# A change to a kernel

A Trainium2 kernel in raw Bass. Each change is traced through the code before it is run; then its result is given, and at the end why.

## The inputs

The reference program's inputs, by name, type and shape:

~~~text
x: float32 [8, 128, 512]
ctx_4096: float32 [8, 128, 512]
g_xattn: float32 [1]
g_ffn: float32 [1]
L0_ffn_gate_qweight: int32 [64, 1376]
L0_ffn_gate_scales: float32 [4, 1376]
L0_ffn_gate_qzeros: int32 [4, 172]
L0_ffn_gate_g_idx: int32 [512]
L0_ffn_up_qweight: int32 [64, 1376]
L0_ffn_up_scales: float32 [4, 1376]
L0_ffn_up_qzeros: int32 [4, 172]
L0_ffn_up_g_idx: int32 [512]
L0_ffn_down_qweight: int32 [172, 512]
L0_ffn_down_scales: float32 [10, 512]
L0_ffn_down_qzeros: int32 [10, 64]
L0_ffn_down_g_idx: int32 [1376]
~~~

## The kernel

This version passes the check below. Parts that the changes do not touch are left out, as marked.

~~~python
from contextlib import ExitStack
import concourse.bass as bass
from concourse import mybir
from concourse.alu_op_type import AluOpType as ALU
ACT = mybir.ActivationFunctionType
F32 = mybir.dt.float32
F16 = mybir.dt.float16
BF16 = mybir.dt.bfloat16
I32 = mybir.dt.int32
U8 = mybir.dt.uint8
AX_X = mybir.AxisListType.X
ABSMAX = bass.bass_isa.ReduceOp.absmax
P = 128
# ... lines 14 to 18 left out
def at(start, size=1):
    return bass.ds(start, size)
# ... lines 21 to 23 left out
def wait_if(eng, semaphore, value):
    if not isinstance(value, int) or value > 0:
        eng.wait_ge(semaphore, value)
def run_first(eng, body):
    body(0, 0)
    body(1, 1)
    with eng.Fori(1, 4) as j:
        for u in range(2):
            body(2 * j + u, u)
    for i in range(8, 11):
        body(i, i % 2)
def run_second(eng, body):
    with eng.Fori(0, 5) as j:
        for u in range(2):
            body(2 * j + u, u)
    body(10, 0)
def flamingo_gated_block(nc, x, ctx_in, g_xattn, g_ffn, gate_q, gate_s, gate_z, gate_i,
                         up_q, up_s, up_z, up_i, down_q, down_s, down_z, down_i, out):
    B, S, D = x.shape
    INTER = gate_q.shape[1]
    GI, GD = gate_s.shape[0], down_s.shape[0]
    KT = D // P
    NT = -(-INTER // P)
    NPAD = NT * P
    HALF = B * S // 2
    BH = HALF // S
    LASTK = INTER - (NT - 1) * P
    TABLE = 2 * NPAD + D
    SCALE = float(S) ** -0.5
    assert S == P and D == 512 and HALF == 512 and KT == 4 and NT == 11 and GD <= 32
    with ExitStack() as stack:
        def sb(name, shape, dt):
            return stack.enter_context(nc.sbuf_tensor(name, shape, dt))
        def sem(name):
            return stack.enter_context(nc.semaphore(name))
        EARLY = B * D + 4 * 2 * D
        shared = sb("shared", [P, EARLY + TABLE], F32)
        ctx_sb = shared[:, 0:B * D].rearrange("p (b d) -> p b d", b=B)
        early = [shared[:, (B + 2 * n) * D:(B + 2 * n + 2) * D].rearrange("p (u d) -> p u d", u=2) for n in range(4)]
        query, ctxT, queryT, normed = early
        scale_rows = shared[:, EARLY:EARLY + TABLE]
        hidden = shared[:, 0:NT * B * S].bitcast(F16).rearrange("p (a i m) -> p a i m", a=2, i=NT)
        h_hi, h_lo = hidden[:, 0], hidden[:, 1]
        x_sb = sb("x_sb", [P, B, D], F32)
        nT_hi = sb("nT_hi", [P, KT, B * S], F16)
        nT_lo = sb("nT_lo", [P, KT, B * S], F16)
        qw = sb("qw", [P, 2, NPAD], I32)
        qd = sb("qd", [P, NT, D], I32)
# ... lines 72 to 87 stand in the diff
        h_f32 = work[:, 8 * D:10 * D].rearrange("p (u n) -> p u n", u=2)
        probs = sb("probs", [P, 2, P], F32)
# ... lines 90 to 96 stand in the diff
        top = sb("top", [P, 8], F32)
        top2 = sb("top2", [P, 16], F32)
        exp2 = top2[:, 0:3]
        inv2 = top2[:, 3:6]
        c_w = top2[:, 6:9]
        kappa = top2[:, 9:10]
        silu_scale = top2[:, 10:11]
        tau_a = top2[:, 11:12]
        tau = top2[:, 12:13]
        stats = sb("stats", [P, 2, B, 6], F32)
# ... lines 107 to 112 stand in the diff
        queryT_ps = [psum[:, 2], psum[:, 3]]
        score_ps = psum[:, 4, 0:P]
        value_ps = psum[:, 5]
        nT_ps = [psum[:, 6], psum[:, 7]]
        s_ps, z_ps = psum[:, 0:2], psum[:, 2:4]
        gate_ps = [psum[:, 4], psum[:, 5]]
        up_ps = [psum[:, 6], psum[:, 7]]
# ... lines 120 to 130 stand in the diff
        inv_made, probs_made, valued, x2_made = sem("inv_made"), sem("probs_made"), sem("valued"), sem("x2_made")
        n_turned, n_hi_made, n_lo_made = sem("n_turned"), sem("n_hi_made"), sem("n_lo_made")
        split_step, zeros_step, zeros_made = sem("split_step"), sem("zeros_step"), sem("zeros_made")
        idx_step, onehot_made = sem("idx_step"), sem("onehot_made")
        qw_unpacked, qd_unpacked = sem("qw_unpacked"), sem("qd_unpacked")
        own_top, all_top, scalar_step, scalars_made, tanh_made = (sem(n) for n in ("own_top", "all_top", "scalar_step", "scalars_made", "tanh_made"))
        gathered, diff_made, w_formed, w_hi_made, w_lo_made = (sem(n) for n in ("gathered", "diff_made", "w_formed", "w_hi_made", "w_lo_made"))
        acc_ready, silu_made, h_formed, h_hi_made, h_lo_made = (sem(n) for n in ("acc_ready", "silu_made", "h_formed", "h_hi_made", "h_lo_made"))
        down_ready, out_formed, stored = sem("down_ready"), sem("out_formed"), sem("stored")
# ... lines 140 to 164 stand in the diff
            sp.wait_ge(stored, 16 * B)
        @block.gpsimd
# ... lines 167 to 172 stand in the diff
                               pattern=[[-1, P]], channel_multiplier=1).then_inc(ident_made, 1)
# ... lines 174 to 207 stand in the diff
                                   w_hi[:, at(i), :, :].rearrange("p a t n -> p (a t n)"), ALU.subtract).then_inc(w_lo_made, 1)
            def low_w_down(i, u):
                pool.wait_ge(w_hi_made, NT + i + 1)
                pool.tensor_tensor(flat(wd[:, at(i), 1]), w_f32[:, u, 0:D], flat(wd[:, at(i), 0]), ALU.subtract).then_inc(w_lo_made, 1)
            def low_h(half, i, u):
                n = half * NT + i
                pool.wait_ge(h_hi_made, n + 1)
                pool.tensor_tensor(flat(h_lo[:, at(i), half * HALF:(half + 1) * HALF]), h_f32[:, u, :],
                                   flat(h_hi[:, at(i), half * HALF:(half + 1) * HALF]), ALU.subtract).then_inc(h_lo_made, 1)
            def first_half(i, u):
                if not isinstance(i, int) or i + 2 < NT:
                    low_w_gate_up(i + 2, u)
                low_h(0, i, u)
            def second_half(i, u):
                low_w_down(i, u ^ 1)
                low_h(1, i, u ^ 1)
            low_w_gate_up(0, 0)
            low_w_gate_up(1, 1)
            run_first(pool, first_half)
            run_second(pool, second_half)
        @block.vector
        def _(dve):
            def ln_stats(ln, b):
                n = mv_count[ln, b]
                if ln == 0:
                    dve.wait_ge(x_in[b], 16)
                else:
                    dve.wait_ge(x2_made, b + 1)
# ... lines 236 to 247 stand in the diff
                dve.wait_ge(max_made, b + 1)
                dve.tensor_scalar(smax[:, 1, b:b + 1], smax[:, 0, b:b + 1], SCALE, None, ALU.mult).then_inc(bias_made, 1)
            def normalise(b):
                dve.wait_ge(exp_made, b + 1)
                dve.reciprocal(smax[:, 3, b:b + 1], smax[:, 2, b:b + 1]).then_inc(inv_made, 1)
                dve.wait_ge(inv_made, b + 1)
                dve.tensor_scalar(probs[:, b % 2, :], probs[:, b % 2, :], smax[:, 3, b:b + 1], None, ALU.mult).then_inc(probs_made, 1)
            def residual(b):
                dve.wait_ge(valued, b + 1)
                if b == 0:
                    dve.wait_ge(tanh_made, 1)
# ... lines 259 to 287 stand in the diff
                for n, (lo, hi) in enumerate(((0, a), (a, bb), (bb, bb + GD * D // P))):
                    dve.tensor_reduce(top[:, n:n + 1], scale_flat[:, lo:hi], AX_X, ALU.max,
                                      apply_absolute_value=True).then_inc(own_top, 1)
            def scalars():
                dve.wait_ge(all_top, 1)
                dve.tensor_scalar(top[:, 3:6], top[:, 3:6], FLOOR, None, ALU.max).then_inc(scalar_step, 1)
                dve.wait_ge(scalar_step, 1)
                dve.tensor_scalar(exp2.bitcast(I32), top[:, 3:6].bitcast(I32), 0x7F800000, None, ALU.bitwise_and).then_inc(scalar_step, 1)
                dve.wait_ge(scalar_step, 2)
                dve.reciprocal(inv2, exp2).then_inc(scalar_step, 1)
                dve.wait_ge(scalar_step, 3)
                dve.tensor_scalar(c_w, inv2, 2.0 ** WBITS, None, ALU.mult).then_inc(scalars_made, 1)
                dve.tensor_scalar(kappa, inv2[:, 0:1], 2.0 ** KBITS, None, ALU.mult).then_inc(scalars_made, 1)
                dve.tensor_scalar(silu_scale, exp2[:, 0:1], 2.0 ** -(XBITS + WBITS), None, ALU.mult).then_inc(scalars_made, 1)
                dve.scalar_tensor_tensor(out=tau_a, in0=exp2[:, 0:1], scalar=2.0 ** -(XBITS + 2 * WBITS + KBITS), in1=exp2[:, 1:2],
                                         op0=ALU.mult, op1=ALU.mult).then_inc(scalar_step, 1)
                dve.wait_ge(scalar_step, 4)
                dve.wait_ge(tanh_made, 1)
                dve.scalar_tensor_tensor(out=tau, in0=tau_a, scalar=exp2[:, 2:3], in1=tanhs[:, 1:2],
                                         op0=ALU.mult, op1=ALU.mult).then_inc(scalars_made, 1)
            def unpack_gate_up():
                dve.wait_ge(qw_in, 64)
                dve.wait_ge(rows_cleared, 3)
                dve.tensor_scalar(qw[0:64, :, :], qw[0:64, :, :], 0x0F0F0F0F, None, ALU.bitwise_and).then_inc(qw_unpacked, 1)
                dve.tensor_scalar(qw[64:P, :, :], qw[64:P, :, :], 4, 0x0F0F0F0F, ALU.logical_shift_right, ALU.bitwise_and).then_inc(qw_unpacked, 1)
            def zeros():
                dve.wait_ge(zeros_in, 48)
                zb = zq[:, :].bitcast(U8)
# ... lines 316 to 375 stand in the diff
                for tb in range(2):
                    nib = qw[:, tb, :].bitcast(U8)
                    dve.tensor_tensor(diff[:, tb * D:(tb + 1) * D].rearrange("p (t n) -> p t n", t=KT),
                                      nib.rearrange("p (n t) -> p t n", t=KT)[:, :, at(i * P, P)], z_ps[:, tb, :].rearrange("p (t n) -> p t n", t=KT),
                                      ALU.subtract).then_inc(diff_made, 1)
                for tb in range(2):
                    dve.wait_ge(diff_made, 2 * i + tb + 1)
                    wait_if(dve, w_lo_made, i - 1)
                    dve.scalar_tensor_tensor(out=w_f32[:, u, tb * D:(tb + 1) * D], in0=diff[:, tb * D:(tb + 1) * D], scalar=c_w[:, tb:tb + 1],
                                             in1=s_ps[:, tb, :], op0=ALU.mult, op1=ALU.mult).then_inc(w_formed, 1)
            def dequant_down(i, u):
                dve.wait_ge(gathered, NT + i + 1)
                dve.wait_ge(w_formed, 2 * NT + i)
                dve.tensor_tensor(diff[:, 0:D], flat(qd[:, at(i), :]), zd_ps, ALU.subtract).then_inc(diff_made, 1)
                dve.wait_ge(diff_made, 2 * NT + i + 1)
                dve.wait_ge(w_lo_made, NT + i - 1)
                dve.scalar_tensor_tensor(out=w_f32[:, u, 0:D], in0=diff[:, 0:D], scalar=c_w[:, 2:3], in1=sd_ps,
                                         op0=ALU.mult, op1=ALU.mult).then_inc(w_formed, 1)
            def form_hidden(n, u):
                dve.wait_ge(silu_made, n + 1)
                wait_if(dve, h_lo_made, n - 1)
                dve.scalar_tensor_tensor(out=h_f32[:, u, :], in0=silu[:, u, :], scalar=kappa, in1=up_ps[u],
                                         op0=ALU.mult, op1=ALU.mult).then_inc(h_formed, 1)
# ... lines 399 to 411 stand in the diff
            dve.wait_ge(qd_in, 16 * NT)
            dve.tensor_scalar(qd[:, :, :], qd[:, :, :], lane[:, 2:3], lane[:, 3:4], ALU.logical_shift_right, ALU.bitwise_and).then_inc(qd_unpacked, 1)
            dve.wait_ge(qd_unpacked, 1)
            run_second(dve, second_half)
            with dve.Fori(0, B) as m:
                dve.wait_ge(down_ready, m + 1)
                row = flat(x_sb[:, at(m), :])
                dve.scalar_tensor_tensor(out=row, in0=flat(psum[:, at(m), :]), scalar=tau, in1=row,
# ... lines 420 to 450 stand in the diff
                    act.wait_ge(valued, b - 1)
                act.activation(probs[:, b % 2, :], score_ps, ACT.Exp, bias=smax[:, 1, b:b + 1], scale=SCALE,
                               accum_out=smax[:, 2, b:b + 1]).then_inc(exp_made, 1)
            def n_high(b):
# ... lines 455 to 468 stand in the diff
            def high_w_down(i, u):
                act.wait_ge(w_formed, 2 * NT + i + 1)
                act.activation(flat(wd[:, at(i), 0]), w_f32[:, u, 0:D], ACT.Copy).then_inc(w_hi_made, 1)
            def gate_silu(n, u):
                act.wait_ge(acc_ready, n + 1)
                wait_if(act, h_formed, n - 1)
                act.activation(silu[:, u, :], gate_ps[u], ACT.Silu, scale=silu_scale).then_inc(silu_made, 1)
            def high_h(half, i, u):
                act.wait_ge(h_formed, half * NT + i + 1)
                act.activation(flat(h_hi[:, at(i), half * HALF:(half + 1) * HALF]), h_f32[:, u, :], ACT.Copy).then_inc(h_hi_made, 1)
            def first_half(i, u):
                if not isinstance(i, int) or i + 2 < NT:
                    high_w_gate_up(i + 2, u)
                gate_silu(i, u)
                high_h(0, i, u)
            def second_half(i, u):
                high_w_down(i, u ^ 1)
                gate_silu(NT + i, u ^ 1)
                high_h(1, i, u ^ 1)
            high_w_gate_up(0, 0)
            high_w_gate_up(1, 1)
            act.wait_ge(scalars_made, 4)
            run_first(act, first_half)
            run_second(act, second_half)
        @block.tensor
        def _(pe):
            def turn(b):
                pe.wait_ge(ctx_loaded[b], 16)
                if b >= 2:
                    pe.wait_ge(turned_copied, 2 * (b - 1))
                for t in range(KT):
                    pe.transpose(ctxT_ps[b % 2][:, t * P:(t + 1) * P], ctx_sb[:, b, t * P:(t + 1) * P], ident[:, :])
                pe.wait_ge(query_made, b + 1)
                for t in range(KT):
                    mm = pe.transpose(queryT_ps[b % 2][:, t * P:(t + 1) * P], query[:, b % 2, t * P:(t + 1) * P], ident[:, :])
                mm.then_inc(turned, 1)
            def scores(b):
                pe.wait_ge(turned_copied, 2 * (b + 1))
                if b:
                    pe.wait_ge(exp_made, b)
                for t in range(KT):
                    mm = pe.matmul(score_ps, queryT[:, b % 2, t * P:(t + 1) * P], ctxT[:, b % 2, t * P:(t + 1) * P],
                                   start=(t == 0), stop=(t == KT - 1))
                mm.then_inc(scored, 1)
            def values(b):
                pe.wait_ge(probs_made, b + 1)
                if b:
                    pe.wait_ge(x2_made, b)
                pe.matmul(value_ps, probs[:, b % 2, :], ctx_sb[:, b, :], start=True, stop=True).then_inc(valued, 1)
            def turn_normed(b):
                pe.wait_ge(normed_made, b + 1)
                if b >= 2:
                    pe.wait_ge(n_lo_made, b - 1)
                for t in range(KT):
                    mm = pe.transpose(nT_ps[b % 2][:, t * P:(t + 1) * P], normed[:, b % 2, t * P:(t + 1) * P], ident[:, :])
                mm.then_inc(n_turned, 1)
# ... lines 525 to 553 stand in the diff
                    pe.wait_ge(w_lo_made, i + 1)
                wait_if(pe, h_formed, n - 1)
                tok = slice(half * HALF, (half + 1) * HALF)
                for tb, acc in enumerate((gate_ps[u], up_ps[u])):
                    for t in range(KT):
                        hi = flat(w_hi[:, at(i), tb, t * P:(t + 1) * P])
                        lo = flat(w_lo[:, at(i), tb, t * P:(t + 1) * P])
                        pe.matmul(acc, hi, nT_hi[:, t, tok], start=(t == 0), stop=False)
                        pe.matmul(acc, hi, nT_lo[:, t, tok], start=False, stop=False)
                        mm = pe.matmul(acc, lo, nT_hi[:, t, tok], start=False, stop=(t == KT - 1))
                mm.then_inc(acc_ready, 1)
            def first_half(i, u):
                if not isinstance(i, int) or i + 2 < NT:
# ... lines 567 to 575 stand in the diff
            gather_gate_up(1)
            pe.wait_ge(n_lo_made, B)
            run_first(pe, first_half)
            run_second(pe, second_half)
            pe.wait_ge(w_lo_made, 2 * NT)
            for half in range(2):
                pe.wait_ge(h_lo_made, (half + 1) * NT)
                with pe.Fori(half * BH, (half + 1) * BH) as m:
                    acc = flat(psum[:, at(m), :])
                    for i in range(NT):
                        hi = flat(h_hi[:, i:i + 1, at(m * P, P)])
                        lo = flat(h_lo[:, i:i + 1, at(m * P, P)])
                        pe.matmul(acc, hi, wd[:, i, 0], start=(i == 0), stop=False)
                        pe.matmul(acc, hi, wd[:, i, 1], start=False, stop=False)
                        mm = pe.matmul(acc, lo, wd[:, i, 0], start=False, stop=(i == NT - 1))
                    mm.then_inc(down_ready, 1)
_INS = ["x", "ctx_4096", "g_xattn", "g_ffn"] + [f"L0_ffn_{m}_{part}" for m in ("gate", "up", "down")
                                                 for part in ("qweight", "scales", "qzeros", "g_idx")]
_OUTS = [((8, 128, 512), "float32")]
def kernel(**inputs):
    import numpy as _np
    import concourse.bacc as _bacc
    from concourse import mybir as _mybir
    from concourse.bass_utils import run_bass_kernel_spmd as _run
    nc = _bacc.Bacc("TRN2", target_bir_lowering=False, num_devices=1)
    arrays, args = {}, []
    for name in _INS:
        a = _np.ascontiguousarray(inputs[name])
        arrays[f"in_{name}_dram"] = a
        args.append(nc.dram_tensor(f"in_{name}_dram", a.shape, _mybir.dt.from_np(a.dtype), kind="ExternalInput").ap())
    for n, (shape, dtype) in enumerate(_OUTS):
        dt = _mybir.dt.from_np(_np.dtype(dtype))
        args.append(nc.dram_tensor(f"out_{n}_dram", shape, dt, kind="ExternalOutput").ap())
    flamingo_gated_block(nc, *args)
    r = _run(nc, [arrays], core_ids=[0])
    return r.results[0]["out_0_dram"]
~~~

## The check

Each version is built for the chip and then run in the instruction-level simulator with its race detector on. The run must end, and the outputs must be finite and agree with the reference within bounds. A version can fail by a data race, a semaphore race, a deadlock, NaN or inf, wrong values, a read of memory that it has not written, or a refusal by the build. The simulator fills memory that was never written with NaN and refuses most reads of bytes that still belong to an earlier tile.

## Change 1, to the kernel above

~~~diff
--- before.py
+++ after.py
@@ -72,16 +72,15 @@
         wd = qd[:, :, :].bitcast(F16).rearrange("p i (a n) -> p i a n", a=2)
         w_hi = sb("w_hi", [P, NT, 2, KT * P], F16)
         w_lo = sb("w_lo", [P, NT, 2, KT * P], F16)
-        table = sb("table", [P, TABLE], BF16)
+        table_s = sb("table_s", [P, TABLE], BF16)
+        table_z = sb("table_z", [32, TABLE], BF16)
         ZW = (2 * INTER + D) // 8
         zq = sb("zq", [P, ZW], I32)
         z8 = sb("z8", [P, TABLE], U8)
-        oh_s = sb("oh_s", [P, 2 * D + NPAD], BF16)
-        oh_z = sb("oh_z", [P, 2 * D + NPAD], BF16)
+        onehot = sb("onehot", [P, 2 * D + NPAD], BF16)
         work = sb("work", [P, 10 * D], F32)
-        IDX = 2 * D + INTER
-        idx_i = work[:, 0:IDX].bitcast(I32)
-        idx_f = work[:, 5 * D:5 * D + IDX]
+        idx_i = [work[:, 0:2 * D].bitcast(I32), scale_rows[:, 0:INTER].bitcast(I32)]
+        idx_f = [work[:, 2 * D:4 * D], scale_rows[:, INTER:2 * INTER]]
         w_f32 = work[:, 0:4 * D].rearrange("p (u n) -> p u n", u=2)
         diff = work[:, 4 * D:6 * D]
         silu = work[:, 6 * D:8 * D].rearrange("p (u n) -> p u n", u=2)
@@ -90,7 +89,7 @@
         ident = sb("ident", [P, P], F32)
         scale_flat = sb("scale_flat", [P, 2 * GI * INTER // P + GD * D // P], F32)
         lane = sb("lane", [P, 4], I32)
-        pick = sb("pick", [P, 2], F32)
+        pick = sb("pick", [P, 1], F32)
         half_pow = sb("half_pow", [P, 1], F32)
         gates = sb("gates", [P, 2], F32)
         tanhs = sb("tanhs", [P, 2], F32)
@@ -107,6 +106,7 @@
         mv = sb("mv", [P, 2, B, 2], F32)
         veps = sb("veps", [P, 2, B], F32)
         rstd = sb("rstd", [P, 2, B], F32)
+        shift = sb("shift", [P, 2, B], F32)
         smax = sb("smax", [P, 4, B], F32)
         psum = stack.enter_context(nc.psum_tensor("psum", [P, 8, 512], F32))
         ctxT_ps = [psum[:, 0], psum[:, 1]]
@@ -120,11 +120,11 @@
         sd_ps, zd_ps = psum[:, 0], psum[:, 2]
         x_in = [sem(f"x_in{b}") for b in range(B)]
         ctx_loaded = [sem(f"ctx_loaded{b}") for b in range(B)]
-        gates_in, flat_in, rows_in, zeros_in, idx_in = (sem(n) for n in ("gates_in", "flat_in", "rows_in", "zeros_in", "idx_in"))
+        gates_in, flat_in, rows_in, zeros_in, idx_in, idx_down_in = (sem(n) for n in ("gates_in", "flat_in", "rows_in", "zeros_in", "idx_in", "idx_down_in"))
         qw_in, qd_in = sem("qw_in"), sem("qd_in")
         const_made, ident_made, rows_cleared = sem("const_made"), sem("ident_made"), sem("rows_cleared")
         lane_made = sem("lane_made")
-        stats_made, mv_made, veps_made, rstd_made = sem("stats_made"), sem("mv_made"), sem("veps_made"), sem("rstd_made")
+        stats_made, mv_made, veps_made, rstd_made, shift_made = (sem(n) for n in ("stats_made", "mv_made", "veps_made", "rstd_made", "shift_made"))
         normed_made, query_made = sem("normed_made"), sem("query_made")
         turned, turned_copied = sem("turned"), sem("turned_copied")
         scored, max_made, bias_made, exp_made = sem("scored"), sem("max_made"), sem("bias_made"), sem("exp_made")
@@ -140,25 +140,40 @@
         block = stack.enter_context(nc.Block())
         def column(vec, lo, n):
             return bass.AP(tensor=vec.tensor, offset=vec.offset + lo, ap=[[0, P], [1, n]])
-        ln_order = [(0, 0), (0, 1)]
-        for s in range(B + 2):
-            ln_order += [(0, s + 2)] * (s + 2 < B) + [(1, s - 1)] * (0 <= s - 1 < B)
+        CHUNKS = [(n, min(n + 5 * P, TABLE)) for n in range(0, TABLE, 5 * P)]
+        FIRST_SPLIT = 5
+        ln_order = [(0, 0), (0, 1), (0, 2)]
+        for s in range(B + 1):
+            ln_order += [(0, s + 3)] * (s + 3 < B) + [(1, s - 1)] * (s >= 1)
         mv_count = {key: n + 1 for n, key in enumerate(ln_order)}
         @block.sync
         def _(sp):
+            a = GI * INTER // P
+            small = [(gates[:, 0:1], column(g_xattn, 0, 1), gates_in), (gates[:, 1:2], column(g_ffn, 0, 1), gates_in)]
+            small += [(scale_flat[:, lo:hi], src.rearrange("g n -> (g n)").rearrange("(p c) -> p c", p=P), flat_in)
+                      for lo, hi, src in ((0, a, gate_s), (a, 2 * a, up_s), (2 * a, 2 * a + GD * D // P, down_s))]
+            for r in (0, 64, 96):
+                small += [(scale_rows[r:r + GI, 0:INTER], gate_s, rows_in), (scale_rows[r:r + GI, NPAD:NPAD + INTER], up_s, rows_in),
+                          (scale_rows[r:r + GD, 2 * NPAD:TABLE], down_s, rows_in)]
+            small += [(qw[64 * h:64 * h + 64, tb, 0:INTER], src, qw_in)
+                      for h in range(2) for tb, src in enumerate((gate_q, up_q))]
+            small += [(zq[0:GI, 0:INTER // 8], gate_z, zeros_in), (zq[0:GI, INTER // 8:2 * INTER // 8], up_z, zeros_in),
+                      (zq[0:GD, 2 * INTER // 8:ZW], down_z, zeros_in)]
+            small += [(idx_i[0][:, 0:D], column(gate_i, 0, D), idx_in), (idx_i[0][:, D:2 * D], column(up_i, 0, D), idx_in)]
             for b in range(B):
                 sp.dma_start(x_sb[:, b, :], x[b]).then_inc(x_in[b], 16)
                 sp.dma_start(ctx_sb[:, b, :], ctx_in[b]).then_inc(ctx_loaded[b], 16)
                 if b == 1:
-                    for h in range(2):
-                        sp.dma_start(qw[64 * h:64 * h + 64, 0, 0:INTER], gate_q).then_inc(qw_in, 16)
-                        sp.dma_start(qw[64 * h:64 * h + 64, 1, 0:INTER], up_q).then_inc(qw_in, 16)
+                    sp.wait_ge(rows_cleared, 3)
+                for dst, src, landed in small[5 * (b - 1):5 * b] if 1 <= b < B - 1 else []:
+                    sp.dma_start(dst, src).then_inc(landed, 16)
+            assert len(small) <= 5 * (B - 2)
             for i in range(NT):
                 rows = min(P, INTER - i * P) // 8
                 src = bass.AP(tensor=down_q.tensor, offset=down_q.offset + 16 * i * D, ap=[[D, rows], [0, 8], [1, D]])
-                if i == NT - 1:
-                    sp.wait_ge(rows_cleared, 2)
                 sp.dma_start(qd[0:8 * rows, i, :], src).then_inc(qd_in, 16)
+            sp.wait_ge(split_step, 4 * len(CHUNKS))
+            sp.dma_start(idx_i[1], column(down_i, 0, INTER)).then_inc(idx_down_in, 16)
             with sp.Fori(0, B) as m:
                 sp.wait_ge(out_formed, m + 1)
                 sp.dma_start(out[bass.ds(m, 1)].rearrange("a s d -> (a s) d"), x_sb[:, bass.ds(m, 1), :].rearrange("p a d -> p (a d)")).then_inc(stored, 16)
@@ -167,6 +182,7 @@
         def _(pool):
             pool.memset(scale_rows, 0.0).then_inc(rows_cleared, 1)
             pool.memset(qd[:, NT - 1, :], 0).then_inc(rows_cleared, 1)
+            pool.memset(table_z[:, :].bitcast(I32), 0).then_inc(const_made, 1)
             pool.memset(ident[:, :], 0.0).then_inc(ident_made, 1)
             pool.wait_ge(ident_made, 1)
             pool.affine_select(out=ident[:, :], in_=ident[:, :], compare_op=ALU.not_equal, fill=1.0, base=0,
@@ -174,34 +190,35 @@
             pool.memset(qw[:, :, INTER:NPAD], 0).then_inc(rows_cleared, 1)
             pool.iota(lane[:, 0:1], pattern=[[0, 1]], base=0, channel_multiplier=1).then_inc(const_made, 1)
             pool.memset(half_pow[:, :], -0.5).then_inc(const_made, 1)
-            def tables():
-                n = 0
-                for lo, hi in ((0, NPAD), (NPAD, 2 * NPAD), (2 * NPAD, TABLE)):
-                    yield lambda lo=lo, hi=hi: pool.tensor_copy(table[:, lo:hi], scale_rows[:, lo:hi])
-                    yield lambda lo=lo, hi=hi: pool.tensor_tensor(scale_rows[64:P, lo:hi], scale_rows[64:P, lo:hi], table[64:P, lo:hi], ALU.subtract)
-                    yield lambda lo=lo, hi=hi: pool.tensor_copy(table[64:P, lo:hi], scale_rows[64:P, lo:hi])
-                    yield lambda lo=lo, hi=hi: pool.tensor_tensor(table[96:P, lo:hi], scale_rows[96:P, lo:hi], table[96:P, lo:hi], ALU.subtract)
             def rstds(ln, b):
-                pool.wait_ge(mv_made, mv_count[ln, b])
+                n = mv_count[ln, b]
+                pool.wait_ge(mv_made, n)
                 pool.tensor_scalar(veps[:, ln, b:b + 1], mv[:, ln, b, 1:2], EPS, None, ALU.add).then_inc(veps_made, 1)
-                pool.wait_ge(veps_made, mv_count[ln, b])
+                pool.wait_ge(veps_made, n)
                 pool.tensor_tensor(rstd[:, ln, b:b + 1], veps[:, ln, b:b + 1], half_pow[:, :], ALU.pow).then_inc(rstd_made, 1)
-            pieces = list(tables())
-            done = 0
+                pool.wait_ge(rstd_made, n)
+                pool.tensor_scalar(shift[:, ln, b:b + 1], mv[:, ln, b, 0:1], rstd[:, ln, b:b + 1], -1.0,
+                                   ALU.mult, ALU.mult).then_inc(shift_made, 1)
+            def split(c, part):
+                lo, hi = CHUNKS[c]
+                pool.wait_ge(split_step, 4 * c + 2 * part + 1)
+                if part == 0:
+                    pool.tensor_tensor(scale_rows[64:P, lo:hi], scale_rows[64:P, lo:hi], table_s[64:P, lo:hi], ALU.subtract).then_inc(split_step, 1)
+                else:
+                    pool.tensor_tensor(table_s[96:P, lo:hi], scale_rows[96:P, lo:hi], table_s[96:P, lo:hi], ALU.subtract).then_inc(split_step, 1)
+                pool.wait_ge(split_step, 4 * c + 2 * part + 2)
+            pieces = [(c, part) for c in range(len(CHUNKS)) for part in range(2)]
+            pool.wait_ge(const_made, 3)
             for n, (ln, b) in enumerate(ln_order):
-                if n == 0:
-                    pool.wait_ge(const_made, 2)
                 rstds(ln, b)
-                if n == 3:
-                    pool.wait_ge(rows_in, 16 * 9)
+                if n == 5:
                     pool.wait_ge(own_top, 3)
                     pool.partition_all_reduce(top[:, 3:6], top[:, 0:3], P, ABSMAX).then_inc(all_top, 1)
-                if n >= 3 and done < len(pieces):
-                    pool.wait_ge(rstd_made, n + 1)
-                    pieces[done]().then_inc(split_step, 1)
-                    done += 1
-                    pool.wait_ge(split_step, done)
-            assert done == len(pieces)
+                if n >= FIRST_SPLIT and pieces:
+                    pool.wait_ge(shift_made, n + 1)
+                    split(*pieces.pop(0))
+            for piece in pieces:
+                split(*piece)
             def low_w_gate_up(i, u):
                 pool.wait_ge(w_hi_made, i + 1)
                 pool.tensor_tensor(w_lo[:, at(i), :, :].rearrange("p a t n -> p (a t n)"), w_f32[:, u, :],
@@ -236,12 +253,6 @@
                 dve.bn_stats(stats[:, ln, b, :], x_sb[:, b, :]).then_inc(stats_made, 1)
                 dve.wait_ge(stats_made, n)
                 dve.bn_aggr(mv[:, ln, b, :], stats[:, ln, b, :]).then_inc(mv_made, 1)
-            def make_query(b):
-                dve.wait_ge(rstd_made, mv_count[0, b])
-                if b >= 2:
-                    dve.wait_ge(turned, b - 1)
-                dve.tensor_scalar(query[:, b % 2, :], x_sb[:, b, :], mv[:, 0, b, 0:1], rstd[:, 0, b:b + 1],
-                                  ALU.subtract, ALU.mult).then_inc(query_made, 1)
             def score_max(b):
                 dve.wait_ge(scored, b + 1)
                 dve.tensor_reduce(smax[:, 0, b:b + 1], score_ps, AX_X, ALU.max, negate=True).then_inc(max_made, 1)
@@ -259,29 +270,18 @@
                 dve.wait_ge(query_made, b + 1)
                 dve.scalar_tensor_tensor(out=x_sb[:, b, :], in0=value_ps, scalar=tanhs[:, 0:1], in1=x_sb[:, b, :],
                                          op0=ALU.mult, op1=ALU.add).then_inc(x2_made, 1)
-            def make_normed(b):
-                dve.wait_ge(rstd_made, mv_count[1, b])
-                if b >= 2:
-                    dve.wait_ge(n_turned, b - 1)
-                dve.tensor_scalar(normed[:, b % 2, :].rearrange("p (t h r) -> p t h r", t=KT, h=2),
-                                  x_sb[:, b, :].rearrange("p (r t h) -> p t h r", t=KT, h=2), mv[:, 1, b, 0:1], rstd[:, 1, b:b + 1],
-                                  ALU.subtract, ALU.mult).then_inc(normed_made, 1)
             def n_low(b):
                 dve.wait_ge(n_hi_made, b + 1)
                 dve.scalar_tensor_tensor(out=nT_lo[:, :, b * S:(b + 1) * S], in0=nT_ps[b % 2].rearrange("p (t m) -> p t m", t=KT),
                                          scalar=2.0 ** XBITS, in1=nT_hi[:, :, b * S:(b + 1) * S],
                                          op0=ALU.mult, op1=ALU.subtract).then_inc(n_lo_made, 1)
             def lanes():
-                dve.wait_ge(const_made, 1)
+                dve.wait_ge(const_made, 3)
                 dve.tensor_scalar(lane[:, 1:2], lane[:, 0:1], 31, None, ALU.bitwise_and).then_inc(lane_made, 1)
                 dve.tensor_scalar(lane[:, 2:3], lane[:, 0:1], 7, 2, ALU.bitwise_and, ALU.logical_shift_left).then_inc(lane_made, 1)
-                dve.memset(pick[:, 1:2], -1.0).then_inc(lane_made, 1)
                 dve.memset(lane[:, 3:4], 15).then_inc(lane_made, 1)
-                dve.wait_ge(lane_made, 4)
-                dve.tensor_copy(pick[:, 0:1], lane[:, 1:2]).then_inc(lane_made, 1)
-                dve.tensor_copy(pick[32:64, 1:2], lane[32:64, 1:2]).then_inc(lane_made, 1)
-                dve.wait_ge(lane_made, 6)
-                dve.memset(pick[32:64, 0:1], -1.0).then_inc(lane_made, 1)
+                dve.wait_ge(lane_made, 3)
+                dve.tensor_copy(pick[:, :], lane[:, 1:2]).then_inc(lane_made, 1)
             def own_tops():
                 dve.wait_ge(flat_in, 48)
                 a, bb = GI * INTER // P, 2 * GI * INTER // P
@@ -316,60 +316,48 @@
                 two = z8[:, 0:2 * NPAD].rearrange("p (a n) -> p a n", a=2)[:, :, 0:INTER].rearrange("p a (b h) -> p a b h", h=2)
                 one = z8[:, 2 * NPAD:TABLE].rearrange("p (b h) -> p b h", h=2)
                 for h in range(2):
-                    dve.tensor_scalar(two[32:32 + GI, :, :, h], zb[32:32 + GI, 0:INTER].rearrange("p (a b) -> p a b", a=2),
+                    dve.tensor_scalar(two[0:GI, :, :, h], zb[0:GI, 0:INTER].rearrange("p (a b) -> p a b", a=2),
                                       4 * h, 15, ALU.logical_shift_right, ALU.bitwise_and).then_inc(zeros_step, 1)
-                    dve.tensor_scalar(one[32:32 + GD, :, h], zb[32:32 + GD, INTER:INTER + D // 2],
+                    dve.tensor_scalar(one[0:GD, :, h], zb[0:GD, INTER:INTER + D // 2],
                                       4 * h, 15, ALU.logical_shift_right, ALU.bitwise_and).then_inc(zeros_step, 1)
-                dve.wait_ge(zeros_step, 4)
-                dve.wait_ge(split_step, 12)
-                for tb in range(2):
-                    dve.tensor_scalar(table[32:32 + GI, tb * NPAD:tb * NPAD + INTER], z8[32:32 + GI, tb * NPAD:tb * NPAD + INTER],
-                                      1.0, None, ALU.add).then_inc(zeros_made, 1)
-                dve.tensor_scalar(table[32:32 + GD, 2 * NPAD:TABLE], z8[32:32 + GD, 2 * NPAD:TABLE], 1.0, None, ALU.add).then_inc(zeros_made, 1)
             def indices(part):
-                lo, hi, groups = ((0, 2 * D, GI), (2 * D, IDX, GD))[part]
-                dve.wait_ge(idx_in, 48)
-                dve.tensor_scalar(idx_f[:, lo:hi], idx_i[:, lo:hi], 0.0, float(groups), ALU.is_lt, ALU.mult).then_inc(idx_step, 1)
+                groups = (GI, GD)[part]
+                if part == 0:
+                    dve.wait_ge(idx_in, 32)
+                else:
+                    dve.wait_ge(idx_down_in, 16)
+                dve.tensor_scalar(idx_f[part], idx_i[part], 0.0, float(groups), ALU.is_lt, ALU.mult).then_inc(idx_step, 1)
                 dve.wait_ge(idx_step, 3 * part + 1)
-                dve.tensor_tensor(idx_f[:, lo:hi], idx_i[:, lo:hi], idx_f[:, lo:hi], ALU.add).then_inc(idx_step, 1)
+                dve.tensor_tensor(idx_f[part], idx_i[part], idx_f[part], ALU.add).then_inc(idx_step, 1)
                 dve.wait_ge(idx_step, 3 * part + 2)
-                dve.tensor_scalar(idx_f[:, lo:hi], idx_f[:, lo:hi], 0.0, float(groups - 1), ALU.max, ALU.min).then_inc(idx_step, 1)
+                dve.tensor_scalar(idx_f[part], idx_f[part], 0.0, float(groups - 1), ALU.max, ALU.min).then_inc(idx_step, 1)
             def onehots(part):
                 dve.wait_ge(idx_step, 3 * part + 3)
-                dve.wait_ge(lane_made, 7)
-                for n, oh in enumerate((oh_s, oh_z)):
-                    if part == 0:
-                        for tb in range(2):
-                            dve.tensor_scalar(oh[:, tb * D:(tb + 1) * D].rearrange("p (t h r) -> p t h r", t=KT, h=2),
-                                              idx_f[:, tb * D:(tb + 1) * D].rearrange("p (r t h) -> p t h r", t=KT, h=2),
-                                              pick[:, n:n + 1], None, ALU.is_equal).then_inc(onehot_made, 1)
-                    else:
-                        dve.memset(oh[:, IDX:2 * D + NPAD], 0.0).then_inc(onehot_made, 1)
-                        dve.tensor_scalar(oh[:, 2 * D:IDX], idx_f[:, 2 * D:IDX], pick[:, n:n + 1], None, ALU.is_equal).then_inc(onehot_made, 1)
-            extras = {0: [lanes, own_tops], 1: [unpack_gate_up], 2: [lambda: indices(0), scalars], 3: [lambda: onehots(0)],
-                      4: [lambda: indices(1)], 5: [lambda: onehots(1)], 8: [zeros]}
-            ln_stats(0, 0)
-            ln_stats(0, 1)
-            make_query(0)
-            make_query(1)
-            for s in range(B + 2):
-                if s + 2 < B:
-                    ln_stats(0, s + 2)
+                dve.wait_ge(lane_made, 4)
+                if part == 0:
+                    for tb in range(2):
+                        dve.tensor_scalar(onehot[:, tb * D:(tb + 1) * D].rearrange("p (t h r) -> p t h r", t=KT, h=2),
+                                          idx_f[0][:, tb * D:(tb + 1) * D].rearrange("p (r t h) -> p t h r", t=KT, h=2),
+                                          pick[:, :], None, ALU.is_equal).then_inc(onehot_made, 1)
+                else:
+                    dve.memset(onehot[:, 2 * D + INTER:2 * D + NPAD], 0.0).then_inc(onehot_made, 1)
+                    dve.tensor_scalar(onehot[:, 2 * D:2 * D + INTER], idx_f[1], pick[:, :], None, ALU.is_equal).then_inc(onehot_made, 1)
+            extras = {0: [lanes], 1: [own_tops], 3: [scalars, unpack_gate_up], 5: [zeros], 7: [lambda: indices(0)], 8: [lambda: onehots(0)]}
+            for b in range(3):
+                ln_stats(0, b)
+            for s in range(B + 3):
+                if s >= 3:
+                    n_low(s - 3)
+                if s + 3 < B:
+                    ln_stats(0, s + 3)
+                for piece in extras.get(s, []):
+                    piece()
                 if s < B:
                     score_max(s)
-                if 0 <= s - 1 < B:
+                    normalise(s)
+                if 1 <= s <= B:
                     residual(s - 1)
                     ln_stats(1, s - 1)
-                if s < B:
-                    normalise(s)
-                if s + 2 < B:
-                    make_query(s + 2)
-                if 0 <= s - 2 < B:
-                    n_low(s - 2)
-                if 0 <= s - 1 < B:
-                    make_normed(s - 1)
-                for piece in extras.get(s, []):
-                    piece()
             def dequant_gate_up(i, u):
                 dve.wait_ge(gathered, i + 1)
                 wait_if(dve, w_formed, 2 * i)
@@ -399,13 +387,18 @@
             def first_half(i, u):
                 if not isinstance(i, int) or i + 2 < NT:
                     dequant_gate_up(i + 2, u)
+                if isinstance(i, int) and i == 0:
+                    indices(1)
+                if isinstance(i, int) and i == 1:
+                    onehots(1)
+                    dve.wait_ge(onehot_made, 4)
                 form_hidden(i, u)
             def second_half(i, u):
                 dequant_down(i, u ^ 1)
                 form_hidden(NT + i, u ^ 1)
             dve.wait_ge(qw_unpacked, 2)
             dve.wait_ge(scalars_made, 4)
-            dve.wait_ge(onehot_made, 8)
+            dve.wait_ge(onehot_made, 2)
             dequant_gate_up(0, 0)
             dequant_gate_up(1, 1)
             run_first(dve, first_half)
@@ -420,31 +413,38 @@
                                          op0=ALU.mult, op1=ALU.add).then_inc(out_formed, 1)
         @block.scalar
         def _(act):
-            act.dma_start(gates[:, 0:1], column(g_xattn, 0, 1)).then_inc(gates_in, 16)
-            act.dma_start(gates[:, 1:2], column(g_ffn, 0, 1)).then_inc(gates_in, 16)
-            a = GI * INTER // P
-            act.dma_start(scale_flat[:, 0:a], gate_s.rearrange("g n -> (g n)").rearrange("(p c) -> p c", p=P)).then_inc(flat_in, 16)
-            act.dma_start(scale_flat[:, a:2 * a], up_s.rearrange("g n -> (g n)").rearrange("(p c) -> p c", p=P)).then_inc(flat_in, 16)
-            act.dma_start(scale_flat[:, 2 * a:], down_s.rearrange("g n -> (g n)").rearrange("(p c) -> p c", p=P)).then_inc(flat_in, 16)
-            act.dma_start(idx_i[:, 0:D], column(gate_i, 0, D)).then_inc(idx_in, 16)
-            act.dma_start(idx_i[:, D:2 * D], column(up_i, 0, D)).then_inc(idx_in, 16)
-            act.dma_start(idx_i[:, 2 * D:IDX], column(down_i, 0, INTER)).then_inc(idx_in, 16)
-            act.dma_start(zq[32:32 + GI, 0:INTER // 8], gate_z).then_inc(zeros_in, 16)
-            act.dma_start(zq[32:32 + GI, INTER // 8:2 * INTER // 8], up_z).then_inc(zeros_in, 16)
-            act.dma_start(zq[32:32 + GD, 2 * INTER // 8:ZW], down_z).then_inc(zeros_in, 16)
-            act.wait_ge(rows_cleared, 1)
-            for r in (0, 64, 96):
-                act.dma_start(scale_rows[r:r + GI, 0:INTER], gate_s).then_inc(rows_in, 16)
-                act.dma_start(scale_rows[r:r + GI, NPAD:NPAD + INTER], up_s).then_inc(rows_in, 16)
-                act.dma_start(scale_rows[r:r + GD, 2 * NPAD:TABLE], down_s).then_inc(rows_in, 16)
-            act.wait_ge(gates_in, 32)
-            act.activation(tanhs[:, :], gates[:, :], ACT.Tanh).then_inc(tanh_made, 1)
             def copies(b):
                 act.wait_ge(turned, b + 1)
                 if b >= 2:
                     act.wait_ge(scored, b - 1)
                 act.activation(ctxT[:, b % 2, :], ctxT_ps[b % 2], ACT.Copy).then_inc(turned_copied, 1)
                 act.activation(queryT[:, b % 2, :], queryT_ps[b % 2], ACT.Copy).then_inc(turned_copied, 1)
+            def make_query(b):
+                act.wait_ge(shift_made, mv_count[0, b])
+                if b >= 2:
+                    act.wait_ge(turned, b - 1)
+                act.activation(query[:, b % 2, :], x_sb[:, b, :], ACT.Identity, bias=shift[:, 0, b:b + 1],
+                               scale=rstd[:, 0, b:b + 1]).then_inc(query_made, 1)
+            def make_normed(b):
+                act.wait_ge(shift_made, mv_count[1, b])
+                if b >= 2:
+                    act.wait_ge(n_turned, b - 1)
+                act.activation(normed[:, b % 2, :].rearrange("p (t h r) -> p t h r", t=KT, h=2),
+                               x_sb[:, b, :].rearrange("p (r t h) -> p t h r", t=KT, h=2), ACT.Identity,
+                               bias=shift[:, 1, b:b + 1], scale=rstd[:, 1, b:b + 1]).then_inc(normed_made, 1)
+            def split(c):
+                lo, hi = CHUNKS[c]
+                if c == 0:
+                    act.wait_ge(rows_in, 16 * 9)
+                else:
+                    act.wait_ge(split_step, 4 * c)
+                act.activation(table_s[:, lo:hi], scale_rows[:, lo:hi], ACT.Copy).then_inc(split_step, 1)
+                act.wait_ge(split_step, 4 * c + 2)
+                act.activation(table_s[64:P, lo:hi], scale_rows[64:P, lo:hi], ACT.Copy).then_inc(split_step, 1)
+            def zero_rows():
+                act.wait_ge(zeros_step, 4)
+                for lo, hi, g in ((0, INTER, GI), (NPAD, NPAD + INTER, GI), (2 * NPAD, TABLE, GD)):
+                    act.activation(table_z[0:g, lo:hi], z8[0:g, lo:hi], ACT.Copy, bias=1.0).then_inc(zeros_made, 1)
             def exponentials(b):
                 act.wait_ge(bias_made, b + 1)
                 if b >= 2:
@@ -455,14 +455,26 @@
                 act.wait_ge(n_turned, b + 1)
                 act.activation(nT_hi[:, :, b * S:(b + 1) * S], nT_ps[b % 2].rearrange("p (t m) -> p t m", t=KT),
                                ACT.Copy, scale=2.0 ** XBITS).then_inc(n_hi_made, 1)
+            make_query(0)
+            make_query(1)
             copies(0)
-            for s in range(B + 2):
+            act.wait_ge(gates_in, 32)
+            act.activation(tanhs[:, :], gates[:, :], ACT.Tanh).then_inc(tanh_made, 1)
+            for s in range(B + 3):
+                if s >= 3:
+                    n_high(s - 3)
+                if 2 <= s < B + 2:
+                    make_normed(s - 2)
+                if s + 1 < B:
+                    copies(s + 1)
+                if s + 2 < B:
+                    make_query(s + 2)
                 if s < B:
                     exponentials(s)
-                if 0 <= s - 2:
-                    n_high(s - 2)
-                if s + 1 < B:
-                    copies(s + 1)
+                if 0 <= s - 4 < len(CHUNKS):
+                    split(s - 4)
+                if s == 7:
+                    zero_rows()
             def high_w_gate_up(i, u):
                 act.wait_ge(w_formed, 2 * i + 2)
                 act.activation(w_hi[:, at(i), :, :].rearrange("p a t n -> p (a t n)"), w_f32[:, u, :], ACT.Copy).then_inc(w_hi_made, 1)
@@ -525,29 +537,29 @@
             pe.wait_ge(ident_made, 2)
             turn(0)
             for s in range(B + 2):
+                if s + 1 < B:
+                    turn(s + 1)
                 if s < B:
                     scores(s)
-                if 0 <= s - 1 < B:
+                if 1 <= s <= B:
                     values(s - 1)
-                if 0 <= s - 2:
+                if s >= 2:
                     turn_normed(s - 2)
-                if s + 1 < B:
-                    turn(s + 1)
             def gather_gate_up(i):
                 wait_if(pe, w_formed, 2 * i)
                 for tb in range(2):
-                    cols = table[:, at(i * P + tb * NPAD, P)]
+                    scale_cols = table_s[:, at(i * P + tb * NPAD, P)]
+                    zero_cols = table_z[:, at(i * P + tb * NPAD, P)]
                     for t in range(KT):
                         k = slice(tb * D + t * P, tb * D + (t + 1) * P)
-                        pe.matmul(s_ps[:, tb, t * P:(t + 1) * P], oh_s[:, k], cols, start=True, stop=True)
-                        mm = pe.matmul(z_ps[:, tb, t * P:(t + 1) * P], oh_z[:, k], cols, start=True, stop=True)
+                        pe.matmul(s_ps[:, tb, t * P:(t + 1) * P], onehot[:, k], scale_cols, start=True, stop=True)
+                        mm = pe.matmul(z_ps[:, tb, t * P:(t + 1) * P], onehot[0:32, k], zero_cols, start=True, stop=True)
                 mm.then_inc(gathered, 1)
             def gather_down(i):
                 pe.wait_ge(w_formed, 2 * NT + i)
-                cols = table[:, 2 * NPAD:TABLE]
                 k = at(i * P + 2 * D, P)
-                pe.matmul(sd_ps, oh_s[:, k], cols, start=True, stop=True)
-                pe.matmul(zd_ps, oh_z[:, k], cols, start=True, stop=True).then_inc(gathered, 1)
+                pe.matmul(sd_ps, onehot[:, k], table_s[:, 2 * NPAD:TABLE], start=True, stop=True)
+                pe.matmul(zd_ps, onehot[0:32, k], table_z[:, 2 * NPAD:TABLE], start=True, stop=True).then_inc(gathered, 1)
             def gate_up(half, i, u):
                 n = half * NT + i
                 if half == 0:
@@ -567,9 +579,11 @@
                     gather_gate_up(i + 2)
                 gate_up(0, i, u)
             def second_half(i, u):
+                pe.wait_ge(onehot_made, 4)
                 gather_down(i)
                 gate_up(1, i, u ^ 1)
-            pe.wait_ge(onehot_made, 8)
+            pe.wait_ge(onehot_made, 2)
+            pe.wait_ge(split_step, 4 * len(CHUNKS))
             pe.wait_ge(zeros_made, 3)
             pe.wait_ge(turned_copied, 2 * B)
             gather_gate_up(0)
~~~

### Trace

1. The diff, hunk by hunk.
- Hunk 1: `table` becomes `table_s` [128] and `table_z` [32]; `oh_s`/`oh_z` become one `onehot`; `idx_i`/`idx_f` become lists over `work` and `scale_rows`.
- Hunks 2 and 3: `pick` shrinks to one column; `shift` is added.
- Hunk 4: semaphores `idx_down_in` and `shift_made` are added.
- Hunk 5: `CHUNKS`, `FIRST_SPLIT = 5`, a new `ln_order`; small loads move to the sync queue; the down index load waits on `split_step`.
- Hunks 6 and 7: Pool clears `table_z`, computes `shift`, and runs only the subtracting halves of the split.
- Hunks 8 to 12: `make_query` and `make_normed` leave DVE; `zeros`, `indices`, `onehots` and the DVE stage loop change.
- Hunks 13 and 14: ACT gains `make_query`, `make_normed`, `split`, `zero_rows`, and a loop over `range(B + 3)`.
- Hunks 15 and 16: PE turns one block ahead and gathers with `table_z` and `onehot[0:32]`.

2. Space. `table_s` and `table_z` are each 3328 * 2 = 6656 bytes, against one such table before. One onehot of (1024 + 1408) * 2 = 4864 bytes goes away. Growth is 1792 bytes plus 64 for `shift`, less 4 for `pick`. The visible large tensors come to about 204000 bytes against roughly 208 KiB (212992) usable, so no suspicion arises.

3. Small loads. The list holds 2 + 3 + 9 + 4 + 3 + 2 = 23 entries, within 5 * 6 = 30. Each is issued at b = 1 or later, after `sp.wait_ge(rows_cleared, 3)`. Pool makes all three increments (scale_rows, qd row 10, qw padding) in its preamble with no wait except on its own `ident_made`. Loads therefore land after the memsets, the `qd` row included. Writers precede readers.

4. `ln_order` by hand for B = 8. It starts (0,0), (0,1), (0,2); s=0 adds (0,3); s=1 adds (0,4), (1,0); s=2 adds (0,5), (1,1); s=3 adds (0,6), (1,2); s=4 adds (0,7), (1,3); s=5 to 8 add (1,4) to (1,7). That is 16 entries. Counts: (0,4) is 5, (1,0) is 6, (0,5) is 7, (1,1) is 8, (0,6) is 9. The DVE order of `ln_stats` (three up front, then (0,s+3) and (1,s-1)) is the same, so the counts of `stats_made` and `mv_made` agree.

5. Query and normed operands. ACT computes rstd*x + shift with shift = -mean*rstd, which equals (x - mean)*rstd. `pool.wait_ge(rstd_made, n)` stands before the shift, and ACT waits `shift_made`, which follows rstd in that chain. ScalarE takes scale and bias as per-partition pointers by the Trainium skill's page "ScalarE: Activation LUTs". The query buffer is reused after `turned` reaches b - 1, after its transposes. `residual` waits `query_made`, so ACT's read of `x_sb` precedes its overwrite. No race here.

6. The PE order: `turn(s+1)` precedes `scores(s)`. For s = 1, `turn(2)` waits `turned_copied` 2, given by `copies(0)`. ACT `copies(2)` at its s = 1 waits `scored` 1, given by `scores(0)`, already issued ahead. This pair makes progress.

7. The split protocol. CHUNKS has 6 entries (3328 / 640 rounded up), 24 increments. For chunk 0: ACT copies (1), Pool subtracts (2), ACT copies rows 64 up (3), Pool subtracts rows 96 up (4). Every increment is gated by the preceding value, and chunk c waits 4c, so the values alternate without ambiguity. The arithmetic of the handshake is sound; its placement in the two programs is the open question.

8. Where Pool enters it. The loop says `if n >= FIRST_SPLIT and pieces:`, then `pool.wait_ge(shift_made, n + 1)` and `split(*pieces.pop(0))`. At n = 5 Pool has run `rstds(1, 0)`, making `shift_made` 6. It waits `own_top` 3, which DVE produces at its s = 1 before `ln_stats(1, 0)`, so that passes. Then `split(0, 0)` issues `pool.wait_ge(split_step, 1)`. Pool issues nothing after this until `split_step` is 1; entry n = 6 is behind it in program order.

9. Who raises `split_step` to 1? The only source is ACT's `split(0)`: `act.activation(table_s[:, lo:hi], ...).then_inc(split_step, 1)`. It is called by `if 0 <= s - 4 < len(CHUNKS): split(s - 4)`, hence at the end of ACT's stage s = 4. Pool's other increments lie behind its own wait.

10. Can ACT reach stage 4 with `shift_made` at 6? Before the loop: queries 0 and 1 need counts 1 and 2. s=0: `make_query(2)` needs 3. s=1: `make_query(3)` needs 4. s=2: `make_normed(0)` needs 6 and `make_query(4)` needs 5; both are met. s=3: `n_high(0)` runs, then `make_normed(1)` issues `act.wait_ge(shift_made, mv_count[1, 1])`, a wait for 8. Count 8 comes from Pool's n = 7. Had it passed, `make_query(5)` in the same stage would need 7, which is n = 6.

11. Is there another way for `shift_made` to advance? `rstds` on Pool is its sole producer, and no later call can issue past the wait of step 8. So ACT at s = 3 waits for Pool's n = 7, while Pool at n = 5 waits for ACT's s = 4. The cycle does not depend on timing or data.

12. The rest follows: DVE stops in `normalise(3)` at `exp_made` 4, since `exponentials(3)` lies behind ACT's stuck wait. The sync queue stops at `split_step` 24, and `stored` never reaches 128.

13. Remaining places, briefly. `zero_rows` writes `table_z` after its memset, because DVE's `lanes` waited `const_made` 3 before `zeros`. Down indices reuse `scale_rows` only after `split_step` 24 and fit, as 2*INTER is at most 2816 of 3328 columns. `onehot[0:32]` against `table_z` matches on 32 partitions. None of these produces an earlier failure in the stages reached.

14. Forecast: the two-engine cycle of steps 8 to 11 is certain on every schedule. No race or bad read was found in the instructions that execute before it, so the run should stop with all engines waiting.

Verdict before the run: it deadlocks (chance of passing: 3 in 100).

### Result

The version deadlocked.

~~~text
DeadlockException: Deadlock detected!
simulate(): machine quiescent with 17 timeline(s) still parked — deadlock:
  Core 0: PL waits for ACT, ACT waits for PL.
  The program has branches, so an instruction said to be still to come may never run.
  Core 0: PL is stuck at I-181 (TensorTensor, kernel.py:206): split_step (Sem148) is 0 and must be >= 1. ACT I-953 (Activation, kernel.py:441) would add 1, but comes 18 instructions after I-926, where ACT is stuck; 23 more instructions would add to it.
  Core 0: ACT is stuck at I-926 (Activation, kernel.py:432): shift_made (Sem132) i
~~~

## Trying a fix

Steps 8 to 11 hold: PL I-181 is Pool's `split(0, 0)` waiting `split_step` 1; ACT I-926 is the `shift_made` wait of step 10, its value cut off. A repair can pair each Pool chunk with ACT's stage; raising `FIRST_SPLIT` alone leaves later pieces behind.

~~~diff
--- before.py
+++ after.py
@@ -142,5 +142,5 @@
             return bass.AP(tensor=vec.tensor, offset=vec.offset + lo, ap=[[0, P], [1, n]])
         CHUNKS = [(n, min(n + 5 * P, TABLE)) for n in range(0, TABLE, 5 * P)]
-        FIRST_SPLIT = 5
+        assert len(CHUNKS) == B - 2
         ln_order = [(0, 0), (0, 1), (0, 2)]
         for s in range(B + 1):
@@ -208,5 +208,4 @@
                     pool.tensor_tensor(table_s[96:P, lo:hi], scale_rows[96:P, lo:hi], table_s[96:P, lo:hi], ALU.subtract).then_inc(split_step, 1)
                 pool.wait_ge(split_step, 4 * c + 2 * part + 2)
-            pieces = [(c, part) for c in range(len(CHUNKS)) for part in range(2)]
             pool.wait_ge(const_made, 3)
             for n, (ln, b) in enumerate(ln_order):
@@ -215,9 +214,8 @@
                     pool.wait_ge(own_top, 3)
                     pool.partition_all_reduce(top[:, 3:6], top[:, 0:3], P, ABSMAX).then_inc(all_top, 1)
-                if n >= FIRST_SPLIT and pieces:
+                if ln == 1 and b >= 2:
                     pool.wait_ge(shift_made, n + 1)
-                    split(*pieces.pop(0))
-            for piece in pieces:
-                split(*piece)
+                    for part in range(2):
+                        split(b - 2, part)
             def low_w_gate_up(i, u):
                 pool.wait_ge(w_hi_made, i + 1)
~~~

Chunk c now follows `rstds(1, c + 2)`, the last shift ACT needs before `split(c)` in stage c + 4. With `FIRST_SPLIT = 9`, piece (3, 0) would await `mv_made` 16 behind `n_low(5)`, which needs ACT's stage 8, while ACT's stage 7 awaits that piece. Pairing avoids this; all 24 increments remain. The main risk is a race or wrong value in the later gather or index code that the deadlock hid; the printed waits there appear sufficient. Chance of passing: 85 in 100.

The patched version passed the check.

The run confirms that pairing chunk c with entry (1, c + 2) removes the cycle and that no second fault shows in the check; it was not run on a chip. The patch cures the fault and keeps the handshake with ACT. It gives up the change's spreading of single parts over successive entries: Pool now does both parts of a chunk in one visit. The case of `FIRST_SPLIT = 9`, argued before the run, was not run.

## Why change 1 failed

An increment that stands behind a queue's blocked wait is not made, so two queues that each need such an increment from the other both stop. This follows from the code and the message. Before the change Pool did every step of the split itself, so each of its `split_step` waits was for its own earlier increments and none needed ACT. A chip would hang too: the Trainium skill's hang page names unsatisfiable semaphore waits as a cause.

The trace in hindsight. The forecast was right, and steps 8 to 11 decided it. The 24 increments of step 7 match the message, one named plus "23 more instructions".

Step 1 is false in its numbering: "Hunks 15 and 16: PE" points past the diff, which has 15 hunks. PE is in 14 and 15; "Hunks 13 and 14: ACT" should be 12 and 13, and "Hunks 8 to 12" should be 8 to 11. The verdict does not rest on it.

The first run left open the claims of step 13 on `zero_rows` and the down indices, because it stopped before those lines. The patched version runs them unchanged and passes.

To carry over. When a change adds a handshake between two in-order engine programs, find for each blocking wait the stage in which the peer raises it, and list what that peer needs from the waiting engine before that increment; here Pool's n = 5 waited for ACT's s = 4, which needed Pool's n = 7 and, by `make_normed(2)`, n = 9.
